# CIN tower: reworked layer 1 and 2 unit schedule, smaller plain product ring, product ring reuse waits, sum-store handshake and MLP buffer placement

A Trainium2 kernel in raw Bass, reviewed for correctness before it was run.

## The reference

~~~python
import numpy as np
import jax
import jax.numpy as jnp
def _softmax(x, axis=-1):
    return jax.nn.softmax(x, axis=axis)
def _gelu(x):
    return jax.nn.gelu(x, approximate=True)
def _silu(x):
    return jax.nn.silu(x)
def _sigmoid(x):
    return jax.nn.sigmoid(x)
def _layernorm(x, axis=-1, eps=1e-05):
    m = jnp.mean(x, axis=axis, keepdims=True)
    v = jnp.var(x, axis=axis, keepdims=True)
    return (x - m) / jnp.sqrt(v + eps)
def _scatter_add(tgt, idx, src, axis=0):
    return tgt.at[idx].add(src)
def _segment_sum(src, seg, n):
    return jax.ops.segment_sum(src, seg, n)
kernel_name = 'mk_dlrm_tower_d1_rec_r8_556bc9'
def setup_inputs(seed: int=0):
    np.random.seed(seed)
    _w = jnp.asarray
    def _rec_inputs():
        import jax
        import jax.numpy as jnp
        _tk = jax.random.key(seed)
        dense_ctx = jax.random.normal(jax.random.fold_in(_tk, 190), (2048, 16), jnp.float32)
        ids = jnp.stack([jax.random.randint(jax.random.fold_in(_tk, 200 + f), (2048,), 0, v, jnp.int32) for f, v in enumerate([12500, 12500, 125000, 1250, 125000, 1000, 12500, 12500, 125000, 1000, 1250, 1250, 125000, 125000, 12500, 12500, 1250, 1000, 1250, 12500, 12500, 1000, 125000, 1250, 125000, 1000, 1250, 1000, 1250, 1000, 12500, 125000, 1250, 1000, 12500, 1000, 1000, 1250, 1250])], axis=1)
        tbl_0 = 0.05 * jax.random.normal(jax.random.fold_in(_tk, 500 + 0), (12500, 16), jnp.float32)
        tbl_1 = 0.05 * jax.random.normal(jax.random.fold_in(_tk, 500 + 1), (12500, 16), jnp.float32)
        tbl_2 = 0.05 * jax.random.normal(jax.random.fold_in(_tk, 500 + 2), (125000, 16), jnp.float32)
        tbl_3 = 0.05 * jax.random.normal(jax.random.fold_in(_tk, 500 + 3), (1250, 16), jnp.float32)
        tbl_4 = 0.05 * jax.random.normal(jax.random.fold_in(_tk, 500 + 4), (125000, 16), jnp.float32)
        tbl_5 = 0.05 * jax.random.normal(jax.random.fold_in(_tk, 500 + 5), (1000, 16), jnp.float32)
        tbl_6 = 0.05 * jax.random.normal(jax.random.fold_in(_tk, 500 + 6), (12500, 16), jnp.float32)
        tbl_7 = 0.05 * jax.random.normal(jax.random.fold_in(_tk, 500 + 7), (12500, 16), jnp.float32)
        tbl_8 = 0.05 * jax.random.normal(jax.random.fold_in(_tk, 500 + 8), (125000, 16), jnp.float32)
        tbl_9 = 0.05 * jax.random.normal(jax.random.fold_in(_tk, 500 + 9), (1000, 16), jnp.float32)
        tbl_10 = 0.05 * jax.random.normal(jax.random.fold_in(_tk, 500 + 10), (1250, 16), jnp.float32)
        tbl_11 = 0.05 * jax.random.normal(jax.random.fold_in(_tk, 500 + 11), (1250, 16), jnp.float32)
        tbl_12 = 0.05 * jax.random.normal(jax.random.fold_in(_tk, 500 + 12), (125000, 16), jnp.float32)
        tbl_13 = 0.05 * jax.random.normal(jax.random.fold_in(_tk, 500 + 13), (125000, 16), jnp.float32)
        tbl_14 = 0.05 * jax.random.normal(jax.random.fold_in(_tk, 500 + 14), (12500, 16), jnp.float32)
        tbl_15 = 0.05 * jax.random.normal(jax.random.fold_in(_tk, 500 + 15), (12500, 16), jnp.float32)
        tbl_16 = 0.05 * jax.random.normal(jax.random.fold_in(_tk, 500 + 16), (1250, 16), jnp.float32)
        tbl_17 = 0.05 * jax.random.normal(jax.random.fold_in(_tk, 500 + 17), (1000, 16), jnp.float32)
        tbl_18 = 0.05 * jax.random.normal(jax.random.fold_in(_tk, 500 + 18), (1250, 16), jnp.float32)
        tbl_19 = 0.05 * jax.random.normal(jax.random.fold_in(_tk, 500 + 19), (12500, 16), jnp.float32)
        tbl_20 = 0.05 * jax.random.normal(jax.random.fold_in(_tk, 500 + 20), (12500, 16), jnp.float32)
        tbl_21 = 0.05 * jax.random.normal(jax.random.fold_in(_tk, 500 + 21), (1000, 16), jnp.float32)
        tbl_22 = 0.05 * jax.random.normal(jax.random.fold_in(_tk, 500 + 22), (125000, 16), jnp.float32)
        tbl_23 = 0.05 * jax.random.normal(jax.random.fold_in(_tk, 500 + 23), (1250, 16), jnp.float32)
        tbl_24 = 0.05 * jax.random.normal(jax.random.fold_in(_tk, 500 + 24), (125000, 16), jnp.float32)
        tbl_25 = 0.05 * jax.random.normal(jax.random.fold_in(_tk, 500 + 25), (1000, 16), jnp.float32)
        tbl_26 = 0.05 * jax.random.normal(jax.random.fold_in(_tk, 500 + 26), (1250, 16), jnp.float32)
        tbl_27 = 0.05 * jax.random.normal(jax.random.fold_in(_tk, 500 + 27), (1000, 16), jnp.float32)
        tbl_28 = 0.05 * jax.random.normal(jax.random.fold_in(_tk, 500 + 28), (1250, 16), jnp.float32)
        tbl_29 = 0.05 * jax.random.normal(jax.random.fold_in(_tk, 500 + 29), (1000, 16), jnp.float32)
        tbl_30 = 0.05 * jax.random.normal(jax.random.fold_in(_tk, 500 + 30), (12500, 16), jnp.float32)
        tbl_31 = 0.05 * jax.random.normal(jax.random.fold_in(_tk, 500 + 31), (125000, 16), jnp.float32)
        tbl_32 = 0.05 * jax.random.normal(jax.random.fold_in(_tk, 500 + 32), (1250, 16), jnp.float32)
        tbl_33 = 0.05 * jax.random.normal(jax.random.fold_in(_tk, 500 + 33), (1000, 16), jnp.float32)
        tbl_34 = 0.05 * jax.random.normal(jax.random.fold_in(_tk, 500 + 34), (12500, 16), jnp.float32)
        tbl_35 = 0.05 * jax.random.normal(jax.random.fold_in(_tk, 500 + 35), (1000, 16), jnp.float32)
        tbl_36 = 0.05 * jax.random.normal(jax.random.fold_in(_tk, 500 + 36), (1000, 16), jnp.float32)
        tbl_37 = 0.05 * jax.random.normal(jax.random.fold_in(_tk, 500 + 37), (1250, 16), jnp.float32)
        tbl_38 = 0.05 * jax.random.normal(jax.random.fold_in(_tk, 500 + 38), (1250, 16), jnp.float32)
        _rk = jax.random.fold_in(_tk, 7)
        W_top1 = 0.0606339 * jax.random.normal(jax.random.fold_in(_tk, 801), (272, 512), jnp.float32)
        W_top2 = 0.0441942 * jax.random.normal(jax.random.fold_in(_tk, 802), (512, 256), jnp.float32)
        W_top3 = 0.0625 * jax.random.normal(jax.random.fold_in(_tk, 803), (256, 1), jnp.float32)
        b_top1 = jnp.zeros((512,), jnp.float32)
        b_top2 = jnp.zeros((256,), jnp.float32)
        return (dense_ctx, ids, tbl_0, tbl_1, tbl_2, tbl_3, tbl_4, tbl_5, tbl_6, tbl_7, tbl_8, tbl_9, tbl_10, tbl_11, tbl_12, tbl_13, tbl_14, tbl_15, tbl_16, tbl_17, tbl_18, tbl_19, tbl_20, tbl_21, tbl_22, tbl_23, tbl_24, tbl_25, tbl_26, tbl_27, tbl_28, tbl_29, tbl_30, tbl_31, tbl_32, tbl_33, tbl_34, tbl_35, tbl_36, tbl_37, tbl_38, W_top1, b_top1, W_top2, b_top2, W_top3)
    dense_ctx, ids, tbl_0, tbl_1, tbl_2, tbl_3, tbl_4, tbl_5, tbl_6, tbl_7, tbl_8, tbl_9, tbl_10, tbl_11, tbl_12, tbl_13, tbl_14, tbl_15, tbl_16, tbl_17, tbl_18, tbl_19, tbl_20, tbl_21, tbl_22, tbl_23, tbl_24, tbl_25, tbl_26, tbl_27, tbl_28, tbl_29, tbl_30, tbl_31, tbl_32, tbl_33, tbl_34, tbl_35, tbl_36, tbl_37, tbl_38, W_top1, b_top1, W_top2, b_top2, W_top3 = _rec_inputs()
    def _L0_rec_setup():
        import jax, jax.numpy as jnp
        import numpy as np
        B, F0, D = (256, 39, 16)
        LAYER_SIZES = [128, 128, 128]
        key = jax.random.key(seed)
        ks = jax.random.split(key, 1 + 2 * len(LAYER_SIZES))
        inputs = jax.random.normal(ks[0], (B, F0, D), dtype=jnp.float32)
        out = {'inputs': inputs}
        field_nums = [F0]
        for i, size in enumerate(LAYER_SIZES):
            fk = field_nums[-1]
            fan_in = F0 * fk
            scale = np.sqrt(2.0 / (fan_in + size)).astype(np.float32)
            out[f'w{i}'] = jax.random.normal(ks[1 + 2 * i], (F0, fk, size), dtype=jnp.float32) * scale
            out[f'b{i}'] = jnp.zeros((size,), dtype=jnp.float32)
            field_nums.append(size // 2)
        return out
    _L0_rec_all = _L0_rec_setup()
    _L0_rec_in = {k: v for k, v in _L0_rec_all.items() if k in ('w0', 'w1', 'w2', 'b0', 'b1', 'b2')}
    del _L0_rec_all
    return {'dense_ctx': dense_ctx, 'ids': ids, 'tbl_0': tbl_0, 'tbl_1': tbl_1, 'tbl_2': tbl_2, 'tbl_3': tbl_3, 'tbl_4': tbl_4, 'tbl_5': tbl_5, 'tbl_6': tbl_6, 'tbl_7': tbl_7, 'tbl_8': tbl_8, 'tbl_9': tbl_9, 'tbl_10': tbl_10, 'tbl_11': tbl_11, 'tbl_12': tbl_12, 'tbl_13': tbl_13, 'tbl_14': tbl_14, 'tbl_15': tbl_15, 'tbl_16': tbl_16, 'tbl_17': tbl_17, 'tbl_18': tbl_18, 'tbl_19': tbl_19, 'tbl_20': tbl_20, 'tbl_21': tbl_21, 'tbl_22': tbl_22, 'tbl_23': tbl_23, 'tbl_24': tbl_24, 'tbl_25': tbl_25, 'tbl_26': tbl_26, 'tbl_27': tbl_27, 'tbl_28': tbl_28, 'tbl_29': tbl_29, 'tbl_30': tbl_30, 'tbl_31': tbl_31, 'tbl_32': tbl_32, 'tbl_33': tbl_33, 'tbl_34': tbl_34, 'tbl_35': tbl_35, 'tbl_36': tbl_36, 'tbl_37': tbl_37, 'tbl_38': tbl_38, 'W_top1': W_top1, 'b_top1': b_top1, 'W_top2': W_top2, 'b_top2': b_top2, 'W_top3': W_top3, 'L0_rec_w0': _L0_rec_in['w0'], 'L0_rec_w1': _L0_rec_in['w1'], 'L0_rec_w2': _L0_rec_in['w2'], 'L0_rec_b0': _L0_rec_in['b0'], 'L0_rec_b1': _L0_rec_in['b1'], 'L0_rec_b2': _L0_rec_in['b2']}
def reference(dense_ctx, ids, tbl_0, tbl_1, tbl_2, tbl_3, tbl_4, tbl_5, tbl_6, tbl_7, tbl_8, tbl_9, tbl_10, tbl_11, tbl_12, tbl_13, tbl_14, tbl_15, tbl_16, tbl_17, tbl_18, tbl_19, tbl_20, tbl_21, tbl_22, tbl_23, tbl_24, tbl_25, tbl_26, tbl_27, tbl_28, tbl_29, tbl_30, tbl_31, tbl_32, tbl_33, tbl_34, tbl_35, tbl_36, tbl_37, tbl_38, W_top1, b_top1, W_top2, b_top2, W_top3, L0_rec_w0, L0_rec_w1, L0_rec_w2, L0_rec_b0, L0_rec_b1, L0_rec_b2):
    import jax
    import jax.numpy as jnp
    def _L0_rec_ref(inputs, w0, w1, w2, b0, b1, b2):
        import jax, jax.numpy as jnp
        import numpy as np
        B, F0, D = (256, 39, 16)
        LAYER_SIZES = [128, 128, 128]
        x0 = inputs
        xk = inputs
        params = [(w0, b0), (w1, b1), (w2, b2)]
        n_layers = len(params)
        direct = []
        for idx, (W, b) in enumerate(params):
            z = jnp.einsum('bhd,bkd,hks->bsd', x0, xk, W) + b[None, :, None]
            z = jax.nn.relu(z)
            if idx != n_layers - 1:
                half = z.shape[1] // 2
                xk = z[:, :half, :]
                direct.append(z[:, half:, :])
            else:
                direct.append(z)
        logit = jnp.sum(jnp.concatenate(direct, axis=1), axis=-1)
        return logit
    e = jnp.stack([tbl_0[ids[:, 0]], tbl_1[ids[:, 1]], tbl_2[ids[:, 2]], tbl_3[ids[:, 3]], tbl_4[ids[:, 4]], tbl_5[ids[:, 5]], tbl_6[ids[:, 6]], tbl_7[ids[:, 7]], tbl_8[ids[:, 8]], tbl_9[ids[:, 9]], tbl_10[ids[:, 10]], tbl_11[ids[:, 11]], tbl_12[ids[:, 12]], tbl_13[ids[:, 13]], tbl_14[ids[:, 14]], tbl_15[ids[:, 15]], tbl_16[ids[:, 16]], tbl_17[ids[:, 17]], tbl_18[ids[:, 18]], tbl_19[ids[:, 19]], tbl_20[ids[:, 20]], tbl_21[ids[:, 21]], tbl_22[ids[:, 22]], tbl_23[ids[:, 23]], tbl_24[ids[:, 24]], tbl_25[ids[:, 25]], tbl_26[ids[:, 26]], tbl_27[ids[:, 27]], tbl_28[ids[:, 28]], tbl_29[ids[:, 29]], tbl_30[ids[:, 30]], tbl_31[ids[:, 31]], tbl_32[ids[:, 32]], tbl_33[ids[:, 33]], tbl_34[ids[:, 34]], tbl_35[ids[:, 35]], tbl_36[ids[:, 36]], tbl_37[ids[:, 37]], tbl_38[ids[:, 38]]], axis=1)
    z = _L0_rec_ref(e, L0_rec_w0, L0_rec_w1, L0_rec_w2, L0_rec_b0, L0_rec_b1, L0_rec_b2)
    z = z.reshape(z.shape[0], -1)
    h = jnp.concatenate([z, dense_ctx], axis=1)
    h = jnp.maximum(h @ W_top1 + b_top1, 0.0)
    h = jnp.maximum(h @ W_top2 + b_top2, 0.0)
    y = h @ W_top3
    return y
_drawn_inputs = setup_inputs
def setup_inputs(seed=0):
    import zlib
    import numpy as np
    out = dict(_drawn_inputs(seed))
    spreads = {'b_top1': (0.0, 2.0),
     'b_top2': (0.0, 2.0),
     'L0_rec_b0': (0.0, 0.348),
     'L0_rec_b1': (0.0, 0.53),
     'L0_rec_b2': (0.0, 0.8)}
    factors = {'tbl_0': 8.0,
     'tbl_1': 8.0,
     'tbl_2': 8.0,
     'tbl_3': 8.0,
     'tbl_4': 8.0,
     'tbl_5': 8.0,
     'tbl_6': 8.0,
     'tbl_7': 8.0,
     'tbl_8': 8.0,
     'tbl_9': 8.0,
     'tbl_10': 8.0,
     'tbl_11': 8.0,
     'tbl_12': 8.0,
     'tbl_13': 8.0,
     'tbl_14': 8.0,
     'tbl_15': 8.0,
     'tbl_16': 8.0,
     'tbl_17': 8.0,
     'tbl_18': 8.0,
     'tbl_19': 8.0,
     'tbl_20': 8.0,
     'tbl_21': 8.0,
     'tbl_22': 8.0,
     'tbl_23': 8.0,
     'tbl_24': 8.0,
     'tbl_25': 8.0,
     'tbl_26': 8.0,
     'tbl_27': 8.0,
     'tbl_28': 8.0,
     'tbl_29': 8.0,
     'tbl_30': 8.0,
     'tbl_31': 8.0,
     'tbl_32': 8.0,
     'tbl_33': 8.0,
     'tbl_34': 8.0,
     'tbl_35': 8.0,
     'tbl_36': 8.0,
     'tbl_37': 8.0,
     'tbl_38': 8.0,
     'L0_rec_w0': 8.0,
     'L0_rec_w1': 6.198,
     'L0_rec_w2': 4.842,
     'dense_ctx': 8.0}
    for name, (base, spread) in spreads.items():
        noise = np.random.default_rng([zlib.crc32(name.encode()), seed]).standard_normal(out[name].shape)
        drawn = base * np.exp(spread * noise) if base else spread * noise
        out[name] = jnp.asarray(drawn.astype(out[name].dtype))
    for name, factor in factors.items():
        out[name] = (out[name] * factor).astype(out[name].dtype)
    return out
~~~

## The kernel before

This version failed with a data race:

~~~text
RaceCondition: Single-core race (core 0)
WRITE(sprod) without proper synchronization with prior op READ(sprod) which is DVE instruction #16, but this WRITE is only synchronized with DVE instructions through #14.
Prior Instruction I-1408 : DVE TensorTensor wait:S[split_used]>=R[DVE_tmp_1405] out=[dt.float32r@p_lo_set+1024:[[2048, 128], [1, 1024]]] in=[dt.float32@sprod_set+1024:[[2048, 128], [1, 1024]], dt.float32r@p_hi_set+1024:[[2048, 128], [1, 1024]]] op=AluOpType.subtract  update:S[lo_ready]++1
Current Instruction I-1410 : DVE TensorTensor out=[dt.float32@sprod_set+1024:[[2048, 128], [1, 1024]]] in=[dt.float32@xk1_set:[[512, 128], [0, 2], [1, 512]], dt.float32@xbc_set+3072:[[20480, 128], [1, 1024]]] op=AluOpType.mult  update:S[sprod_ready]++1
~~~

~~~python
from contextlib import ExitStack
import concourse.bass as bass
from concourse import mybir
def cin_tower(nc: bass.Bass, ids, tables, dense, w_cin0, w_cin1, w_cin2, b_cin, w_top1, b_top1, w_top2, b_top2,
              w_top3, y_out):
    fp32 = mybir.dt.float32
    fp32r = mybir.dt.float32r
    int32 = mybir.dt.int32
    ALU = mybir.AluOpType
    ACT = mybir.ActivationFunctionType
    P = 128
    BATCH, FIELDS = ids.shape
    DIM = tables[0].shape[1]
    NDENSE = dense.shape[1]
    BLOCKS = BATCH // P
    TILES = 4
    TD = DIM // TILES
    COLS = TD * P
    HALF = 64
    C0 = w_cin0.shape[2]
    U0 = 3
    R0 = U0 * FIELDS
    C1 = w_cin1.shape[1]
    WRAP = U0 * (C0 - 1) + U0 - 1 + FIELDS
    H1 = w_top1.shape[1]
    H2 = w_top2.shape[1]
    S, L = True, False
    UNITS0 = [(S, 0, 2, 0), (S, 2, 2, 0), (L, 4, 3, 0)]
    UNITS1 = [(S, 0, 2, 0), (L, 8, 4, 0), (S, 2, 2, 0), (L, 12, 4, 0), (S, 4, 2, 0), (S, 6, 2, 0), (L, 16, 3, 1)]
    UNITS = [UNITS0, UNITS1, UNITS1]
    CHUNKS = [C0, C1, C1]
    SPLIT_CHUNKS = [sum(n for split, _, n, _ in u if split) for u in UNITS]
    ROWS = [R0, P, P]
    def count(kind, *layers):
        return sum(unit[0] == kind for layer in layers for unit in UNITS[layer])
    ORDER = (1, 0, 2)
    STEP_SPLIT, STEP_PLAIN = count(S, 0, 1, 2), count(L, 0, 1, 2)
    RING = 2
    SPLIT_N, PLAIN_N = 2, 4
    assert STEP_SPLIT * TILES % RING == 0 and STEP_PLAIN * TILES % RING == 0
    x_dram = nc.dram_tensor("x_transposed", [BLOCKS, WRAP, DIM * P], fp32)
    s_dram = nc.dram_tensor("direct_sums", [BLOCKS, P, 2, P], fp32)
    ctx = ExitStack()
    with ctx:
        def sb(name, shape, dt=fp32):
            return ctx.enter_context(nc.sbuf_tensor(name, shape, dt))
        def ps(name):
            return ctx.enter_context(nc.psum_tensor(name, [P, 512], fp32))
        def sem(name):
            return ctx.enter_context(nc.semaphore(name))
        w = [sb(f"w{n}", [P, CHUNKS[n] - SPLIT_CHUNKS[n], P]) for n in range(3)]
        w_hi = [sb(f"w{n}_hi", [P, SPLIT_CHUNKS[n], P], fp32r) for n in range(3)]
        w_lo = [sb(f"w{n}_lo", [P, SPLIT_CHUNKS[n], P], fp32r) for n in range(3)]
        bias = sb("bias", [P, 3])
        ident = sb("ident", [P, P])
        ids_sb = sb("ids_sb", [P, BLOCKS, FIELDS], int32)
        idx = sb("idx", [P, FIELDS], int32)
        emb = sb("emb", [P, FIELDS, DIM])
        xT = sb("xT", [2 * FIELDS, DIM * P // 2])
        x3 = sb("x3", [P, COLS])
        xroll = sb("xroll", [P, C0, COLS])
        xbc = sb("xbc", [P, 2, C1, COLS])
        prod = sb("prod", [P, RING, PLAIN_N, COLS])
        sprod = sb("sprod", [P, RING, SPLIT_N, COLS])
        p_hi = sb("p_hi", [P, RING, SPLIT_N, COLS], fp32r)
        p_lo = sb("p_lo", [P, RING, SPLIT_N, COLS], fp32r)
        d01 = sb("d01", [P, TILES, COLS])
        d2 = sb("d2", [P, TILES, COLS])
        s_blk = sb("s_blk", [P, 2, P])
        staged, at = [], 0
        for n in range(3):
            staged.append(xbc[:, 1, :, :].rearrange("p c n -> p (c n)")[:, at * P:(at + SPLIT_CHUNKS[n]) * P]
                          .rearrange("p (c s) -> p c s", s=P))
            at += SPLIT_CHUNKS[n]
        w0_swapped = xbc[:, 1, :, :].rearrange("p c n -> p (c n)")[:, at * P:(at + C0) * P]\
            .rearrange("p (c s) -> p c s", s=P)
        wt1 = xbc[:, 0, 0:2, :]
        wt1d = xbc[0:NDENSE, 0, 2, :]
        wt2 = xbc[:, 0, 3:5, :].rearrange("p a (b n) -> p (a b) n", n=H2)
        wt3 = xbc[:, 0, 5, 0:2]
        bt1 = xbc[:, 0, 5, 2:6]
        bt2 = xbc[:, 0, 5, 6:8]
        dn = xbc[:, 0, 5, 8:8 + BLOCKS * NDENSE].rearrange("p (i n) -> p i n", n=NDENSE)
        dnT = xbc[0:NDENSE, 0, 6:10, :].rearrange("p a n -> p (a n)")
        s01 = xbc[:, 0, 10:14, :].rearrange("p a n -> p (a n)")
        s2 = xbc[:, 0, 14:18, :].rearrange("p a n -> p (a n)")
        h1 = prod[:, 0, :, :]
        h2 = prod[:, 1, 0:2, :]
        y_sb = d01[0:1, :, :].rearrange("p a n -> p (a n)")
        z = [ps("z0"), ps("z1"), ps("z2")]
        tp = [ps("tp0"), ps("tp1")]
        xk = [ps("xk1"), ps("xk2")]
        ph = [*xk, ps("ph2")]
        ids_in = sem("ids_in")
        w_in = sem("w_in")
        ident_ok = sem("ident_ok")
        w0_ready = sem("w0_ready")
        w_hi_ready = sem("w_hi_ready")
        w_lo_ready = sem("w_lo_ready")
        idx_ready = sem("idx_ready")
        gathered = sem("gathered")
        transposed = sem("transposed")
        xT_ready = sem("xT_ready")
        xT_saved = sem("xT_saved")
        l0_in = sem("l0_in")
        xbc_in = [sem("xbc_in0"), sem("xbc_in1")]
        plain_ready = sem("plain_ready")
        plain_used = sem("plain_used")
        sprod_ready = sem("sprod_ready")
        hi_ready = sem("hi_ready")
        lo_ready = sem("lo_ready")
        split_used = sem("split_used")
        s_saved = sem("s_saved")
        z_read = [sem("z0_read"), sem("z1_read"), sem("z2_read")]
        xk_ready = [sem("xk1_ready"), sem("xk2_ready")]
        folds = sem("folds")
        ident_zero = sem("ident_zero")
        mlp_in = sem("mlp_in")
        s_in = sem("s_in")
        dnT_ps = sem("dnT_ps")
        dnT_ready = sem("dnT_ready")
        h1_ps = sem("h1_ps")
        h1_ready = sem("h1_ready")
        h2_ps = sem("h2_ps")
        h2_ready = sem("h2_ready")
        y_ps = sem("y_ps")
        y_ready = sem("y_ready")
        y_out_done = sem("y_out_done")
        block = ctx.enter_context(nc.Block())
        L0_LOADS = 2 * U0
        XBC_LOADS = 2
        XT_BANKS = 2
        XT_SAVES = 2
        W_LOADS = 8
        def done(kind, g, *layers):
            return count(kind, 0) + g * (STEP_SPLIT if kind else STEP_PLAIN) + count(kind, *layers)
        def units_of(g, t, last):
            k = {S: 0, L: 0}
            for layer in ORDER:
                if layer == 0 and last and t == TILES - 1:
                    continue
                for unit in UNITS[layer]:
                    kind = unit[0]
                    per_step = STEP_SPLIT if kind else STEP_PLAIN
                    yield (layer, unit, done(kind, g) + k[kind], (count(kind, 0) + t * per_step + k[kind]) % RING)
                    k[kind] += 1
        def first_units():
            k = {S: 0, L: 0}
            for unit in UNITS[0]:
                yield 0, unit, k[unit[0]], k[unit[0]] % RING
                k[unit[0]] += 1
        ADDS = 10
        def folds_at(i, k):
            return ADDS * (i + 1) + k + 1
        @block.sync
        def _(sp):
            def load_l0(i, t):
                for u in range(U0):
                    rows = slice(u * FIELDS, (u + 1) * FIELDS)
                    src = x_dram[i, 0:FIELDS, t * COLS:(t + 1) * COLS]
                    sp.dma_start(x3[rows, :], src).then_inc(l0_in, 16)
                    first = x_dram[i, u:u + FIELDS, t * COLS:(t + 1) * COLS]
                    row = DIM * P
                    rolled = bass.AP(first.tensor, first.offset, [[row, FIELDS], [U0 * row, C0], [1, COLS]])
                    sp.dma_start(xroll[rows, :, :], rolled).then_inc(l0_in, 16)
            def load_xbc(i, t):
                for a in range(2):
                    n = C1 - a
                    first = x_dram[i, a:a + 1, t * COLS:(t + 1) * COLS]
                    src = bass.AP(first.tensor, first.offset, [[0, HALF], [2 * DIM * P, n], [1, COLS]])
                    sp.dma_start(xbc[a * HALF:(a + 1) * HALF, t % 2, 0:n, :], src).then_inc(xbc_in[t % 2], 16)
            def save_xT(i):
                sp.wait_ge(xT_ready, (i + 1) * XT_BANKS)
                rows = x_dram[i, :, :].rearrange("f (a n) -> (f a) n", a=2)
                n = 2 * (WRAP - FIELDS)
                sp.dma_start(rows[0:2 * FIELDS, :], xT[:, :]).then_inc(xT_saved, 16)
                sp.dma_start(rows[2 * FIELDS:2 * WRAP, :], xT[0:n, :]).then_inc(xT_saved, 16)
            sp.dma_start(ids_sb[:, :, :], ids.rearrange("(i p) f -> p i f", p=P)).then_inc(ids_in, 16)
            for n, src in enumerate((w_cin0[0], w_cin1, w_cin2)):
                r = ROWS[n]
                sp.dma_start(staged[n][0:r, :, :], src[:, 0:SPLIT_CHUNKS[n], :]).then_inc(w_in, 16)
                sp.dma_start(w[n][0:r, :, :], src[:, SPLIT_CHUNKS[n]:CHUNKS[n], :]).then_inc(w_in, 16)
            sp.dma_start(w0_swapped[0:R0, :, :], w_cin0[1]).then_inc(w_in, 16)
            sp.dma_start(bias[:, :], b_cin).then_inc(w_in, 16)
            save_xT(0)
            sp.wait_ge(xT_saved, XT_SAVES * 16)
            load_l0(0, 0)
            load_xbc(0, 0)
            def step(i, t, last):
                g = i * TILES + t
                if not (last and t == TILES - 1):
                    if t == TILES - 1:
                        sp.wait_ge(xT_saved, (i + 2) * XT_SAVES * 16)
                    sp.wait_ge(plain_ready, done(L, g))
                    if t == 0:
                        sp.wait_ge(w_lo_ready, 3)
                    load_l0(i + (t + 1) // TILES, (t + 1) % TILES)
                    load_xbc(i + (t + 1) // TILES, (t + 1) % TILES)
                if t == 1 and not last:
                    save_xT(i + 1)
            with sp.Fori(0, BLOCKS - 1) as i:
                for t in range(TILES):
                    step(i, t, False)
            for t in range(TILES):
                step(BLOCKS - 1, t, True)
            sp.wait_ge(plain_ready, done(L, BLOCKS * TILES - 1))
            with nc.allow_non_contiguous_dma(reason="small bias and weight columns"):
                sp.dma_start(wt1, w_top1[0:2 * P, :].rearrange("(a p) n -> p a n", p=P)).then_inc(mlp_in, 16)
                sp.dma_start(wt1d, w_top1[2 * P:2 * P + NDENSE, :]).then_inc(mlp_in, 16)
                sp.dma_start(wt2, w_top2.rearrange("(a p) n -> p a n", p=P)).then_inc(mlp_in, 16)
                sp.dma_start(wt3, w_top3).then_inc(mlp_in, 16)
                sp.dma_start(bt1, b_top1).then_inc(mlp_in, 16)
                sp.dma_start(bt2, b_top2).then_inc(mlp_in, 16)
                sp.dma_start(dn, dense.rearrange("(i p) n -> p i n", p=P)).then_inc(mlp_in, 16)
            sp.wait_ge(s_saved, (BLOCKS + 1) * 16)
            for n, s in enumerate((s01, s2)):
                sp.dma_start(s.rearrange("p (i n) -> p i n", n=P),
                             s_dram[:, :, n, :].rearrange("i p n -> p i n")).then_inc(s_in, 16)
            sp.wait_ge(y_ready, BATCH // COLS)
            sp.dma_start(y_out.rearrange("b o -> o b"), y_sb).then_inc(y_out_done, 16)
            sp.wait_ge(y_out_done, 16)
        MLP_LOADS = 7
        @block.gpsimd
        def _(pool):
            nc.gpsimd.memset(ident[:, :], 0.0).then_inc(ident_zero, 1)
            pool.wait_ge(ident_zero, 1)
            nc.gpsimd.affine_select(out=ident[:, :], in_=ident[:, :], compare_op=ALU.not_equal, fill=1.0, base=0,
                                    pattern=[[-1, P]], channel_multiplier=1).then_inc(ident_ok, 1)
            nc.gpsimd.memset(idx[:, :], 0).then_inc(folds, ADDS)
            nc.gpsimd.memset(s_blk[:, :, :], 0.0).then_inc(s_saved, 16)
            pool.wait_ge(folds, ADDS)
            pool.wait_ge(ids_in, 16)
            def stage_ids(i):
                nc.gpsimd.tensor_copy(idx[:, :], ids_sb[:, i, :]).then_inc(idx_ready, 1)
            def gather(fields):
                for f in fields:
                    nc.gpsimd.indirect_dma_start(
                        out=emb[:, f, :], out_offset=None, in_=tables[f],
                        in_offset=bass.IndirectOffsetOnAxis(ap=idx[:, f:f + 1], axis=0)).then_inc(gathered, 16)
            def add(i, k, out, a, b):
                pool.wait_ge(folds, folds_at(i, k - 1))
                nc.gpsimd.tensor_tensor(out, a, b, ALU.add).then_inc(folds, 1)
            def fold_tile(i, t, staged=None):
                if staged is not None:
                    pool.wait_ge(idx_ready, staged)
                pool.wait_ge(z_read[2], i * TILES + t + 2)
                for n, d in enumerate((d01, d2)):
                    add(i, 2 * (t - 1) + n, d[:, t, :], d[:, t - 1, :], d[:, t, :])
            def fold_block(i):
                e = TILES - 1
                pool.wait_ge(s_saved, (i + 1) * 16)
                for n, d in enumerate((d01, d2)):
                    add(i, 6 + 2 * n, d[:, e, 0:COLS // 2], d[:, e, 0:COLS // 2], d[:, e, COLS // 2:COLS])
                    add(i, 7 + 2 * n, s_blk[:, n, :], d[:, e, 0:P], d[:, e, P:2 * P])
                pool.wait_ge(folds, folds_at(i, ADDS - 1))
                nc.gpsimd.dma_start(s_dram[i, :, :, :], s_blk[:, :, :]).then_inc(s_saved, 16)
            half = FIELDS // 2
            stage_ids(0)
            pool.wait_ge(idx_ready, 1)
            gather(range(FIELDS))
            pool.wait_ge(transposed, XT_BANKS)
            stage_ids(1)
            pool.wait_ge(idx_ready, 2)
            gather(range(FIELDS))
            def body(i, fetch):
                if fetch:
                    pool.wait_ge(transposed, (i + 2) * XT_BANKS)
                    stage_ids(i + 2)
                    fold_tile(i, 1, staged=i + 3)
                    gather(range(half))
                else:
                    fold_tile(i, 1)
                fold_tile(i, 2)
                if fetch:
                    gather(range(half, FIELDS))
                fold_tile(i, 3)
                fold_block(i)
            with pool.Fori(0, BLOCKS - 2) as i:
                body(i, True)
            body(BLOCKS - 2, False)
            body(BLOCKS - 1, False)
        @block.scalar
        def _(act):
            def save_transposed(i, t):
                act.wait_ge(transposed, i * XT_BANKS + t + 1)
                nc.scalar.activation(xT[:, t * 512:(t + 1) * 512], tp[t][0:2 * FIELDS, :], ACT.Copy).then_inc(xT_ready, 1)
            def feed(layer, t, d, rows, n):
                act.wait_ge(plain_used, n + 1)
                for a in range(2):
                    nc.scalar.activation(xk[layer][a * HALF:(a + 1) * HALF, :], z[layer][0:HALF, :], ACT.Relu,
                                         bias=bias[0:HALF, layer:layer + 1]).then_inc(xk_ready[layer], 1)
                nc.scalar.activation(d[rows, t, :], z[layer][HALF:P, :], ACT.Relu,
                                     bias=bias[HALF:P, layer:layer + 1]).then_inc(z_read[layer], 1)
            for layer in range(3):
                act.nop().then_inc(z_read[layer], 1)
            act.wait_ge(w_in, W_LOADS * 16)
            act.wait_ge(w0_ready, 2)
            for n in range(3):
                r = ROWS[n]
                nc.scalar.activation(w_hi[n][0:r, :, :], staged[n][0:r, :, :], ACT.Copy).then_inc(w_hi_ready, 1)
            for t in range(XT_BANKS):
                save_transposed(0, t)
            def round_high(rows, number, buf, first):
                act.wait_ge(sprod_ready, number + 1)
                if not first:
                    act.wait_ge(split_used, number + 1 - RING)
                nc.scalar.activation(p_hi[0:rows, buf, :, :], sprod[0:rows, buf, :, :],
                                     ACT.Copy).then_inc(hi_ready, 1)
            for _, unit, number, buf in first_units():
                if unit[0]:
                    round_high(R0, number, buf, True)
            feed(0, 0, d01, slice(0, HALF), count(L, 0))
            AHEAD = RING
            def step(i, t, last):
                g = i * TILES + t
                more = not (last and t == TILES - 1)
                splits = {layer: [u[1:] for u in units_of(g, t, last) if u[0] == layer and u[1][0]]
                          for layer in ORDER}
                for _, number, buf in splits[1][AHEAD:]:
                    round_high(P, number, buf, False)
                for _, number, buf in splits[0]:
                    round_high(R0, number, buf, False)
                feed(1, t, d01, slice(HALF, P), done(L, g, 1))
                if t == 1 and not last:
                    act.wait_ge(xT_saved, (i + 1) * XT_SAVES * 16)
                    for n in range(XT_BANKS):
                        save_transposed(i + 1, n)
                for k, (_, number, buf) in enumerate(splits[2]):
                    if k == AHEAD and more:
                        feed0(i, t, g)
                    round_high(P, number, buf, False)
                if more:
                    rounds_ahead(g + 1, t + 1)
                act.wait_ge(plain_used, (done(L, g, 1, 0, 2) if more else done(L, g, 1, 2)) + 1)
                nc.scalar.activation(d2[:, t, :], z[2][:, :], ACT.Relu, bias=bias[:, 2:3]).then_inc(z_read[2], 1)
            def rounds_ahead(g, t):
                ahead = [u for u in units_of(g, t, False) if u[1][0]][:AHEAD]
                for _, _, number, buf in ahead:
                    round_high(P, number, buf, False)
            def feed0(i, t, g):
                if t < TILES - 1:
                    act.wait_ge(folds, folds_at(i - 1, (3, 5, 9)[t]))
                else:
                    act.wait_ge(folds, folds_at(i, 1))
                feed(0, (t + 1) % TILES, d01, slice(0, HALF), done(L, g, 1, 0))
            rounds_ahead(0, 0)
            with act.Fori(0, BLOCKS - 1) as i:
                for t in range(TILES):
                    step(i, t, False)
            for t in range(TILES):
                step(BLOCKS - 1, t, True)
            act.wait_ge(dnT_ps, 1)
            act.wait_ge(mlp_in, MLP_LOADS * 16)
            for n in range(4):
                nc.scalar.activation(dnT[:, n * COLS:(n + 1) * COLS], (tp + ph)[n][0:NDENSE, :],
                                     ACT.Copy).then_inc(dnT_ready, 1)
            for n in range(BATCH // COLS):
                for m in range(H1 // P):
                    act.wait_ge(h1_ps, n * 4 + m + 1)
                    nc.scalar.activation(h1[:, m, :], (z + tp)[m][:, :], ACT.Relu,
                                         bias=bt1[:, m:m + 1]).then_inc(h1_ready, 1)
                for m in range(H2 // P):
                    act.wait_ge(h2_ps, n * 2 + m + 1)
                    nc.scalar.activation(h2[:, m, :], ph[m][:, :], ACT.Relu,
                                         bias=bt2[:, m:m + 1]).then_inc(h2_ready, 1)
                act.wait_ge(y_ps, n + 1)
                nc.scalar.activation(y_sb[:, n * COLS:(n + 1) * COLS], ph[2][0:1, :],
                                     ACT.Copy).then_inc(y_ready, 1)
        @block.vector
        def _(dve):
            dve.wait_ge(w_in, W_LOADS * 16)
            n = SPLIT_CHUNKS[0]
            for part, cs in ((staged[0], slice(0, n)), (w[0], slice(n, C0))):
                nc.vector.tensor_tensor(part[0:R0, :, :], part[0:R0, :, :], w0_swapped[0:R0, cs, :],
                                        ALU.add).then_inc(w0_ready, 1)
            for n in range(3):
                r = ROWS[n]
                dve.wait_ge(w_hi_ready, n + 1)
                nc.vector.tensor_tensor(w_lo[n][0:r, :, :], staged[n][0:r, :, :], w_hi[n][0:r, :, :],
                                        ALU.subtract).then_inc(w_lo_ready, 1)
            def multiply(layer, unit, number, buf, t):
                split, c, n, half = unit
                rows = ROWS[layer]
                x_ap = xroll if layer == 0 else xbc[:, t % 2, :, :]
                xk_ap = x3 if layer == 0 else xk[layer - 1]
                ring, ready = (sprod, sprod_ready) if split else (prod, plain_ready)
                last = nc.vector.tensor_tensor(ring[0:rows, buf, 0:n, :],
                                               xk_ap[0:rows, :].unsqueeze(1).to_broadcast([rows, n, COLS]),
                                               x_ap[0:rows, c:c + n, :], ALU.mult)
                if half:
                    last = nc.vector.tensor_tensor(ring[0:HALF, buf, n, :], xk_ap[0:HALF, :],
                                                   x_ap[0:HALF, c + n, :], ALU.mult)
                last.then_inc(ready, 1)
            def subtract_high(layer, number, buf, first):
                rows = ROWS[layer]
                dve.wait_ge(hi_ready, number + 1)
                if not first:
                    dve.wait_ge(split_used, number + 1 - RING)
                nc.vector.tensor_tensor(p_lo[0:rows, buf, :, :], sprod[0:rows, buf, :, :],
                                        p_hi[0:rows, buf, :, :], ALU.subtract).then_inc(lo_ready, 1)
            def run(units, t, before_layer, first=False):
                pending, layer_now = None, None
                for layer, unit, number, buf in units:
                    if layer != layer_now:
                        before_layer(layer)
                        layer_now = layer
                    if not unit[0] and not first:
                        dve.wait_ge(plain_used, number + 2 - RING)
                    multiply(layer, unit, number, buf, t)
                    if pending is not None:
                        subtract_high(*pending)
                    pending = (layer, number, buf, first) if unit[0] else None
                assert pending is None
            def step(i, t, last):
                g = i * TILES + t
                def before_layer(layer):
                    if layer == 0:
                        dve.wait_ge(l0_in, (g + 2) * L0_LOADS * 16)
                    else:
                        if layer == 1:
                            dve.wait_ge(xbc_in[t % 2], (i * (TILES // 2) + t // 2 + 1) * XBC_LOADS * 16)
                        dve.wait_ge(xk_ready[layer - 1], 2 * (g + 1))
                run(units_of(g, t, last), t, before_layer)
            run(first_units(), 0, lambda layer: dve.wait_ge(l0_in, L0_LOADS * 16), first=True)
            with dve.Fori(0, BLOCKS - 1) as i:
                for t in range(TILES):
                    step(i, t, False)
            for t in range(TILES):
                step(BLOCKS - 1, t, True)
        @block.tensor
        def _(pe):
            def transpose_block(i):
                pe.wait_ge(gathered, (i + 1) * FIELDS * 16)
                if not isinstance(i, int):
                    pe.wait_ge(xT_ready, i * XT_BANKS)
                for t in range(XT_BANKS):
                    for d in range(4):
                        dims = slice(t * 4 + d, FIELDS * DIM, DIM // 2)
                        last = nc.tensor.transpose(tp[t][0:2 * FIELDS, d * P:(d + 1) * P],
                                                   emb[:, :, :].rearrange("p f d -> p (f d)")[:, dims], ident[:, :])
                    last.then_inc(transposed, 1)
            def contract(layer, unit, number, buf):
                split, c, full, half = unit
                pe.wait_ge(lo_ready if split else plain_ready, number + 1)
                for j in range(full + half):
                    ch = c + j
                    r = HALF if j == full else ROWS[layer]
                    start, stop = ch == 0, ch == CHUNKS[layer] - 1
                    if split:
                        hi, lo = p_hi[0:r, buf, j, :], p_lo[0:r, buf, j, :]
                        nc.tensor.matmul(z[layer][:, :], w_hi[layer][0:r, ch, :], hi, start=start, stop=False)
                        nc.tensor.matmul(z[layer][:, :], w_hi[layer][0:r, ch, :], lo, start=False, stop=False)
                        last = nc.tensor.matmul(z[layer][:, :], w_lo[layer][0:r, ch, :], hi, start=False, stop=stop)
                    else:
                        last = nc.tensor.matmul(z[layer][:, :], w[layer][0:r, ch - SPLIT_CHUNKS[layer], :],
                                                prod[0:r, buf, j, :], start=start, stop=stop)
                last.then_inc(split_used if split else plain_used, 1)
            def step(i, t, last):
                g = i * TILES + t
                layer_now = None
                for layer, unit, number, buf in units_of(g, t, last):
                    if layer != layer_now:
                        pe.wait_ge(z_read[layer], g + 2 if layer == 0 else g + 1)
                    if layer_now == 1 and layer != 1 and t == 1 and not last:
                        transpose_block(i + 1)
                    layer_now = layer
                    contract(layer, unit, number, buf)
            pe.nop().then_inc(plain_used, 1)
            pe.wait_ge(ident_ok, 1)
            transpose_block(0)
            pe.wait_ge(w_lo_ready, 3)
            for u in first_units():
                contract(*u)
            with pe.Fori(0, BLOCKS - 1) as i:
                for t in range(TILES):
                    step(i, t, False)
            for t in range(TILES):
                step(BLOCKS - 1, t, True)
            pe.wait_ge(mlp_in, MLP_LOADS * 16)
            for i in range(BLOCKS):
                last = nc.tensor.transpose((tp + ph)[i // 4][0:NDENSE, (i % 4) * P:(i % 4 + 1) * P], dn[:, i, :],
                                           ident[:, :])
            last.then_inc(dnT_ps, 1)
            pe.wait_ge(dnT_ready, 4)
            pe.wait_ge(z_read[2], BLOCKS * TILES + 1)
            pe.wait_ge(s_in, 32)
            for n in range(BATCH // COLS):
                cols = slice(n * COLS, (n + 1) * COLS)
                for m in range(H1 // P):
                    if n > 0:
                        pe.wait_ge(h1_ready, (n - 1) * 4 + m + 1)
                    rows = slice(m * P, (m + 1) * P)
                    nc.tensor.matmul((z + tp)[m][:, :], wt1[:, 0, rows], s01[:, cols], start=True, stop=False)
                    nc.tensor.matmul((z + tp)[m][:, :], wt1[:, 1, rows], s2[:, cols], start=False, stop=False)
                    nc.tensor.matmul((z + tp)[m][:, :], wt1d[:, rows], dnT[:, cols], start=False,
                                     stop=True).then_inc(h1_ps, 1)
                for m in range(H2 // P):
                    pe.wait_ge(h1_ready, (n + 1) * 4)
                    if n > 0:
                        pe.wait_ge(h2_ready, (n - 1) * 2 + m + 1)
                    for k in range(H1 // P):
                        last = nc.tensor.matmul(ph[m][:, :], wt2[:, k, m * P:(m + 1) * P], h1[:, k, :],
                                                start=(k == 0), stop=(k == H1 // P - 1))
                    last.then_inc(h2_ps, 1)
                pe.wait_ge(h2_ready, (n + 1) * 2)
                if n > 0:
                    pe.wait_ge(y_ready, n)
                for k in range(H2 // P):
                    last = nc.tensor.matmul(ph[2][0:1, :], wt3[:, k:k + 1], h2[:, k, :],
                                            start=(k == 0), stop=(k == H2 // P - 1))
                last.then_inc(y_ps, 1)
def kernel(**inputs):
    import numpy as np
    import concourse.bacc as bacc
    from concourse import mybir as mb
    from concourse.bass_utils import run_bass_kernel_spmd
    f32 = np.float32
    w0, w1, w2 = (np.asarray(inputs[f"L0_rec_w{n}"]) for n in range(3))
    fields, _, size = w0.shape
    u0 = 3
    c0 = (fields // 2 + 1 + u0 - 1) // u0
    w_cin0 = np.zeros((2, u0 * fields, c0, size), f32)
    for c in range(c0):
        for u in range(u0):
            r = u0 * c + u
            if r <= fields // 2:
                i = np.arange(fields)
                j = (i + r) % fields
                w_cin0[0, u * fields:(u + 1) * fields, c] = w0[i, j]
                if r > 0:
                    w_cin0[1, u * fields:(u + 1) * fields, c] = w0[j, i]
    def pairs(w):
        h, k, s = w.shape
        full = np.zeros((h + h % 2, k, s), f32)
        full[:h] = w
        return np.ascontiguousarray(full.reshape(-1, 2, k, s).transpose(1, 2, 0, 3).reshape(2 * k, -1, s))
    a = {
        "ids": np.asarray(inputs["ids"]),
        "dense": np.asarray(inputs["dense_ctx"]),
        "w_cin0": w_cin0, "w_cin1": pairs(w1), "w_cin2": pairs(w2),
        "b_cin": np.stack([np.asarray(inputs[f"L0_rec_b{n}"]) for n in range(3)], axis=1),
        "w_top1": np.asarray(inputs["W_top1"]),
        "b_top1": np.asarray(inputs["b_top1"]).reshape(-1, 128).T,
        "w_top2": np.asarray(inputs["W_top2"]),
        "b_top2": np.asarray(inputs["b_top2"]).reshape(-1, 128).T,
        "w_top3": np.asarray(inputs["W_top3"]).reshape(-1, 128).T,
    }
    for f in range(fields):
        a[f"tbl_{f}"] = np.asarray(inputs[f"tbl_{f}"])
    a = {name: np.ascontiguousarray(v) for name, v in a.items()}
    nc = bacc.Bacc("TRN2", target_bir_lowering=False, num_devices=1)
    ap = {name: nc.dram_tensor(name, v.shape, mb.dt.from_np(v.dtype), kind="ExternalInput").ap()
          for name, v in a.items()}
    batch = a["ids"].shape[0]
    y = nc.dram_tensor("y", (batch, 1), mb.dt.float32, kind="ExternalOutput").ap()
    cin_tower(nc, ap["ids"], [ap[f"tbl_{f}"] for f in range(fields)], ap["dense"], ap["w_cin0"], ap["w_cin1"],
              ap["w_cin2"], ap["b_cin"], ap["w_top1"], ap["b_top1"], ap["w_top2"], ap["b_top2"], ap["w_top3"], y)
    r = run_bass_kernel_spmd(nc, [a], core_ids=[0])
    return r.results[0]["y"]
~~~

## The change

The change orders the vector engine's rewrite of a split-product buffer behind the subtraction that last read it, closing the reported race on `sprod`. Layers 1 and 2 now alternate split and plain units in groups of at most three plain chunks, so `prod` shrinks to three chunks per slot. Because one slot of `prod` can no longer hold the four chunks of `h1`, `h1` moves to `d2` and `h2` to the first `prod` slot. The store of the block sums is now awaited right after it is issued, so no seeded semaphore value is needed.

~~~diff
--- before.py
+++ after.py
@@ -25,9 +25,10 @@
     H1 = w_top1.shape[1]
     H2 = w_top2.shape[1]
     S, L = True, False
     UNITS0 = [(S, 0, 2, 0), (S, 2, 2, 0), (L, 4, 3, 0)]
-    UNITS1 = [(S, 0, 2, 0), (L, 8, 4, 0), (S, 2, 2, 0), (L, 12, 4, 0), (S, 4, 2, 0), (S, 6, 2, 0), (L, 16, 3, 1)]
+    UNITS1 = [(S, 0, 2, 0), (L, 8, 3, 0), (S, 2, 2, 0), (L, 11, 3, 0), (S, 4, 2, 0), (L, 14, 3, 0), (S, 6, 2, 0),
+              (L, 17, 2, 1)]
     UNITS = [UNITS0, UNITS1, UNITS1]
     CHUNKS = [C0, C1, C1]
     SPLIT_CHUNKS = [sum(n for split, _, n, _ in u if split) for u in UNITS]
     ROWS = [R0, P, P]
@@ -35,9 +36,9 @@
         return sum(unit[0] == kind for layer in layers for unit in UNITS[layer])
     ORDER = (1, 0, 2)
     STEP_SPLIT, STEP_PLAIN = count(S, 0, 1, 2), count(L, 0, 1, 2)
     RING = 2
-    SPLIT_N, PLAIN_N = 2, 4
+    SPLIT_N, PLAIN_N = 2, 3
     assert STEP_SPLIT * TILES % RING == 0 and STEP_PLAIN * TILES % RING == 0
     x_dram = nc.dram_tensor("x_transposed", [BLOCKS, WRAP, DIM * P], fp32)
     s_dram = nc.dram_tensor("direct_sums", [BLOCKS, P, 2, P], fp32)
     ctx = ExitStack()
@@ -83,10 +84,10 @@
         dn = xbc[:, 0, 5, 8:8 + BLOCKS * NDENSE].rearrange("p (i n) -> p i n", n=NDENSE)
         dnT = xbc[0:NDENSE, 0, 6:10, :].rearrange("p a n -> p (a n)")
         s01 = xbc[:, 0, 10:14, :].rearrange("p a n -> p (a n)")
         s2 = xbc[:, 0, 14:18, :].rearrange("p a n -> p (a n)")
-        h1 = prod[:, 0, :, :]
-        h2 = prod[:, 1, 0:2, :]
+        h1 = d2
+        h2 = prod[:, 0, 0:2, :]
         y_sb = d01[0:1, :, :].rearrange("p a n -> p (a n)")
         z = [ps("z0"), ps("z1"), ps("z2")]
         tp = [ps("tp0"), ps("tp1")]
         xk = [ps("xk1"), ps("xk2")]
@@ -211,9 +212,9 @@
                 sp.dma_start(wt3, w_top3).then_inc(mlp_in, 16)
                 sp.dma_start(bt1, b_top1).then_inc(mlp_in, 16)
                 sp.dma_start(bt2, b_top2).then_inc(mlp_in, 16)
                 sp.dma_start(dn, dense.rearrange("(i p) n -> p i n", p=P)).then_inc(mlp_in, 16)
-            sp.wait_ge(s_saved, (BLOCKS + 1) * 16)
+            sp.wait_ge(s_saved, BLOCKS * 16)
             for n, s in enumerate((s01, s2)):
                 sp.dma_start(s.rearrange("p (i n) -> p i n", n=P),
                              s_dram[:, :, n, :].rearrange("i p n -> p i n")).then_inc(s_in, 16)
             sp.wait_ge(y_ready, BATCH // COLS)
@@ -226,9 +227,8 @@
             pool.wait_ge(ident_zero, 1)
             nc.gpsimd.affine_select(out=ident[:, :], in_=ident[:, :], compare_op=ALU.not_equal, fill=1.0, base=0,
                                     pattern=[[-1, P]], channel_multiplier=1).then_inc(ident_ok, 1)
             nc.gpsimd.memset(idx[:, :], 0).then_inc(folds, ADDS)
-            nc.gpsimd.memset(s_blk[:, :, :], 0.0).then_inc(s_saved, 16)
             pool.wait_ge(folds, ADDS)
             pool.wait_ge(ids_in, 16)
             def stage_ids(i):
                 nc.gpsimd.tensor_copy(idx[:, :], ids_sb[:, i, :]).then_inc(idx_ready, 1)
@@ -247,14 +247,14 @@
                 for n, d in enumerate((d01, d2)):
                     add(i, 2 * (t - 1) + n, d[:, t, :], d[:, t - 1, :], d[:, t, :])
             def fold_block(i):
                 e = TILES - 1
-                pool.wait_ge(s_saved, (i + 1) * 16)
                 for n, d in enumerate((d01, d2)):
                     add(i, 6 + 2 * n, d[:, e, 0:COLS // 2], d[:, e, 0:COLS // 2], d[:, e, COLS // 2:COLS])
                     add(i, 7 + 2 * n, s_blk[:, n, :], d[:, e, 0:P], d[:, e, P:2 * P])
                 pool.wait_ge(folds, folds_at(i, ADDS - 1))
                 nc.gpsimd.dma_start(s_dram[i, :, :, :], s_blk[:, :, :]).then_inc(s_saved, 16)
+                pool.wait_ge(s_saved, (i + 1) * 16)
             half = FIELDS // 2
             stage_ids(0)
             pool.wait_ge(idx_ready, 1)
             gather(range(FIELDS))
@@ -405,8 +405,10 @@
                         before_layer(layer)
                         layer_now = layer
                     if not unit[0] and not first:
                         dve.wait_ge(plain_used, number + 2 - RING)
+                    if unit[0] and not first:
+                        dve.wait_ge(lo_ready, number + 1 - RING)
                     multiply(layer, unit, number, buf, t)
                     if pending is not None:
                         subtract_high(*pending)
                     pending = (layer, number, buf, first) if unit[0] else None
~~~

## The check

The check is the build for the chip, then a run in the instruction-level simulator with its race detector on. The run must end, and the outputs must be finite and agree with the reference within bounds. The ways it can end:

A. it passes
B. a data race: two accesses to the same memory (SBUF, PSUM or DRAM) that nothing orders, a PSUM bank conflict among them
C. a semaphore race: a wait that different increments can meet, or an increment or clear that is not ordered with a wait and can change what the wait sees
D. deadlock or hang: instructions wait on each other for ever, whether the build finds the cycle, the simulator stops, or the run times out
E. NaN or inf turns up in an output or on the way
F. wrong values: finite, but they differ from the reference by more than the check allows
G. a read of memory that was never written or still holds another tile's data, or an access out of bounds
H. the build refuses the kernel: no space, an operand or instruction that the hardware rules do not allow, or a check of the builder such as low-precision accumulation
I. the chip stops the program with an error

## The review, before the run

**`sprod`, the reported race.** Product number n uses buffer n % 2, and its previous reader on the vector engine is subtraction n-2. Subtraction m raises `lo_ready` to m+1. The new `dve.wait_ge(lo_ready, number + 1 - RING)` asks for n-1, which is exactly subtraction n-2. That subtraction had itself waited for `hi_ready`, so ScalarE's read in `round_high` is ordered as well. Numbers 0 and 1 skip the wait and have no predecessor.

**Can that wait block itself?** Per step the vector engine runs mS0 mL0 sS0, mS1 mL1 sS1, mS2 mL2 sS2, mS3 mL3 sS3, mS4 mS5 sS4 mL4 sS5, mS6 mL5 sS6, and so on to mL8 sS9. The tight case is the adjacent pair in layer 0: mS5 needs sS3, which is issued before mS4. The next step's first two products need sS8 and sS9, both issued earlier. The last step drops layer 0 and still ends on a plain unit, so `assert pending is None` holds.

**Cross-engine cycle.**
- mL_k waits for plain contraction k-2, whose preceding split contractions need only subtractions already issued.
- ScalarE runs rS2..rS5, feed 1, rS6, rS7, feed 0, rS8, rS9, then the next step's rS0 and rS1, then the `d2` ReLU. Each round needs a product already reachable and a contraction two numbers back.
- Next-step rS0 needs `xk_ready[0]`, which feed 0 has already given. No cycle found.

**Counts.** `STEP_SPLIT` is 10 and `STEP_PLAIN` is 9. Over four tiles these are 40 and 36, both even, so `buf` equals number % 2 across loop trips. All `done()` waits derive from these counts. The `nop` offset on `plain_used` makes `number + 2 - RING` mean contraction n-2.

**Unit coverage.** Plain chunks are 8–10, 11–13, 14–16, 17–18 and half chunk 19. Split chunks are 0–7. Chunk 0 is still first (`start`) and chunk 19 last (`stop`). The half chunk lands in `ring[0:HALF, buf, 2, :]`, inside `PLAIN_N` = 3. The upper half of `xbc` chunk 19 is never loaded and never read.

**`p_hi`, `p_lo`, `prod`.** Writers wait for `split_used` n-1 or `plain_used` n. TensorE's contraction waited for `lo_ready` or `plain_ready`, so DVE and ScalarE accesses are covered transitively.

**`s_blk` and `s_saved`.** Only the store DMA increments now, one in flight at a time. GpSimd waits for `(i + 1) * 16` before reuse, and SP waits for `BLOCKS * 16` = 256, the exact total. Both halves of `s_blk` are fully written before the first store, so the dropped memset leaves no unwritten bytes.

**`h1 = d2`.** This is the place that deserves the least trust, because GpSimd folds into `d2` until the end. ScalarE's first `h1` write waits for `h1_ps`. TensorE reached that after `s_in` ≥ 32, which SP issued after `s_saved` = 256, which follows the last fold. The chain is complete. Rewrites for later n follow the earlier `h2` matmuls in TensorE order. `h2` overwrites `prod` slot 0 only after all contractions.

**Input loads.** SP waits for `plain_ready` `done(L, g)`. The last unit of a step is plain, so every product of step g-1 has finished before `x3`, `xroll` and the other `xbc` half are rewritten. The MLP weights go to `xbc` half 0, while the final tile uses half 1.

**PSUM.** Eight banks are used: three `z`, two `tp`, two `xk` and `ph2`. `xk1` is rewritten after layer 0's contraction of the step, so layer 1's reads are over. `z` banks are guarded by `z_read`.

**Space and numerics.** About 192 KiB per partition, below the roughly 208 KiB usable that the Trainium skill's "SBUF — State Buffer" gives. The three-term hi/lo product and the fp32 plain chunks are unchanged.

The earlier run stopped in the first step, so later code has less evidence behind it; tracing it found no open pair.

Chances: A 86%, B 5%, C 1%, D 3%, E 0.5%, F 2.5%, G 0.5%, H 1%, I 0.5%.

Forecast: A

## The result

The version passed the check.

## Why

**The failing place, counted out.** Number DVE instructions from 1 in the version before. Two `w0_ready` adds and three `w_lo` subtractions make 5, and the first units add 5 more. The first step then runs product, plain, subtraction, product, plain, subtraction as #11 to #16.

Number 16 is split subtraction 3, which reads `sprod` buffer 1. Two products follow it back to back, and the second writes buffer 1 from `xbc_set+3072`, chunk 6. Of the vector engine's waits up to there, the one that reaches furthest into its own queue is subtraction 3's wait for `hi_ready`, and it led back through ScalarE only to product #14; the `split_used` wait after it reaches less far. This agrees with "only synchronized with DVE instructions through #14".

**What holds now.** The line `dve.wait_ge(lo_ready, number + 1 - RING)` makes product n wait for subtraction n-2. Only subtractions raise `lo_ready`, by one each and in order, so the value names one instruction.

- Within layers 1 and 2, split and plain units now alternate. There, from a layer's second split product on, waiting for `hi_ready` in subtraction n-1 already covers product n-1, which follows subtraction n-2.
- Layer 0 still has two adjacent splits. In the first step its second product is number 7. The last `hi_ready` wait covers product 5 but not subtraction 5, issued after it. The new wait asks for 6, which subtractions 0 to 5 supply.
- The first split product of layer 2 is number 8 and needs subtraction 6, issued after product 7. Again the older waits stop at product 7; the new wait asks for 7.

By this trace, regrouping layers 1 and 2 alone would have moved the race to layer 0; not run. Asking for `number + 2 - RING` would need subtraction n-1. At product 7 that is subtraction 6, which stands later in the same queue, so it would hang; not run.

**Ring and counts.** A step has 10 split and 9 plain units, so 40 and 36 per block, both even. The buffer baked into the loop body therefore stays right on every trip. The half chunk sits at index 2 of `PLAIN_N` = 3, and chunk 19 still closes the sum because the last unit is `(L, 17, 2, 1)`.

**`h1 = d2`.** GpSimd's last fold precedes the last store. `sp.wait_ge(s_saved, BLOCKS * 16)` precedes the loads, `pe.wait_ge(s_in, 32)` precedes the matmul, and `h1_ps` precedes ScalarE's write. Leaving `h1` on `prod[:, 0, :, :]` would have asked a three-chunk slot for index 3; not run.

**`s_saved`.** With the seeding memset gone, 16 stores give 256, the value SP asks for. The old `(BLOCKS + 1) * 16` = 272 would never be met; not run.

**Not settled.** The earlier report names only the first race, so no run shows which other pairs were open then. No run isolates the wait, the regrouping or the `s_saved` change. The pass also does not show how close the values came to their bounds.

## On a chip

The simulator pass leaves open how the `float32r` split products round on the chip; nothing shown covers that. It also does not show that overlapping engines on the chip meet only the orderings the race detector modelled; the traced semaphore chains in the code support this, but no chip run is shown.

## The review in hindsight

The review was right. The deciding step was "The tight case is the adjacent pair in layer 0: mS5 needs sS3, which is issued before mS4." It showed in one sentence that, at the tightest place, the new wait does not ask for a later instruction of its own queue; the paragraph before it had shown that the value names subtraction n-2. Counting 256 for `s_saved` and following the chain from the last fold to the first `h1` write closed the other two risks.

Two points were thinner than they look. The review checked that the wait is correct, but not where it is needed. The first split product of layer 2 depends on it as much as the layer 0 pair does, while most products in the alternating layers are already ordered through `hi_ready`.

It also said "The earlier run stopped in the first step" without counting. Counting DVE instructions to #16 bears it out.

## What to carry to other kernels

When a ring slot is rewritten by the same engine that last read it, with no explicit drain of that engine between the two, find the semaphore that the last read itself raises and check that the rewrite waits for it, directly or through a chain that starts at that read or at a later compute instruction of that engine (not at a later `nop`). The earlier race report shows that a place later in the same queue was not accepted as ordering.

An indirect chain through another engine reaches, in the queue where it starts, no further than the instruction that raised the semaphore at its start. When units are regrouped, look at places where two producers stand side by side and at the next producer after them, since here that is where such a chain fell short: the report shows #14 where #16 was needed.

When a seeded increment is removed, recount every wait on that semaphore on all engines.
